# A change to a kernel

A Trainium2 kernel in Tile. Each change is traced through the code before it is run; then its result is given, and at the end why.

## The inputs

From the reference program:

~~~python
kernel_name = 'mk_conv_seq_d2_conv_nchw256_6d8f5b'
~~~

The reference program's inputs, by name, type and shape:

~~~text
x: float32 [4, 256, 64, 64]
L0_conv_wq: float32 [32, 256]
L0_conv_bq: float32 [32]
L0_conv_wk: float32 [32, 256]
L0_conv_bk: float32 [32]
L0_conv_wv: float32 [256, 256]
L0_conv_bv: float32 [256]
L0_conv_gamma: float32 [1]
L1_conv_gn1_w: float32 [256]
L1_conv_gn1_b: float32 [256]
L1_conv_f_w: float32 [96, 256]
L1_conv_f_b: float32 [96]
L1_conv_v_w: float32 [96, 256]
L1_conv_v_b: float32 [96]
L1_conv_proj_w: float32 [256, 96]
L1_conv_proj_b: float32 [256]
L1_conv_sim_alpha: float32 []
L1_conv_sim_beta: float32 []
L1_conv_ls1: float32 [256]
L1_conv_gn2_w: float32 [256]
L1_conv_gn2_b: float32 [256]
L1_conv_mlp_w1: float32 [1024, 256]
L1_conv_mlp_b1: float32 [1024]
L1_conv_mlp_w2: float32 [256, 1024]
L1_conv_mlp_b2: float32 [256]
L1_conv_ls2: float32 [256]
L1_conv_dw_w: float32 [256]
L1_conv_dw_g: float32 [256]
L1_conv_dw_b: float32 [256]
L1_conv_dw_m: float32 [256]
L1_conv_dw_v: float32 [256]
L1_conv_pw_w: float32 [256, 256]
L1_conv_pw_g: float32 [256]
L1_conv_pw_b: float32 [256]
L1_conv_pw_m: float32 [256]
L1_conv_pw_v: float32 [256]
~~~

## The kernel

This version passes the check below. Parts that the changes do not touch are left out, as marked.

~~~python
from contextlib import ExitStack
import concourse.bass as bass
import concourse.tile as tile
from concourse import mybir
from concourse.masks import make_identity
from concourse._compat import with_exitstack
F32 = mybir.dt.float32
AF = mybir.ActivationFunctionType
ALU = mybir.AluOpType
AX = mybir.AxisListType
P = 128
B, C, H, W = 4, 256, 64, 64
N = H * W
KC = C // P
NB = 512
NBLK = N // NB
XT = 1024
D = 32
# ... lines 19 to 25 left out
LEAD, SLOTS = 10, 10
PC = [
    "gn1_w", "gn1_b", "gn2_w", "gn2_b", "ls1", "proj_b", "ls2", "mlp_b2",
# ... lines 29 to 31 left out
NPV = 14
# ... lines 33 to 35 left out
def attention_then_cluster_block(
    ctx: ExitStack,
    tc: tile.TileContext,
    x: bass.AP,
    wqk: bass.AP,
    wv: bass.AP,
    wfv: bass.AP,
    wproj: bass.AP,
    w1: bass.AP,
    w2: bass.AP,
    wpw: bass.AP,
    pc: bass.AP,
    pv: bass.AP,
    bv: bass.AP,
    v_b: bass.AP,
    consts: bass.AP,
    out: bass.AP,
):
    nc = tc.nc
    PSUM = bass.MemoryType.PSUM
    const = ctx.enter_context(tc.tile_pool(name="const", bufs=1))
    big = ctx.enter_context(tc.tile_pool(name="big", bufs=1))
    spool = ctx.enter_context(tc.tile_pool(name="spool", bufs=N // XT + SLOTS))
    swap = ctx.enter_context(tc.tile_pool(name="swap", bufs=1))
    work = ctx.enter_context(tc.tile_pool(name="work", bufs=2))
    small = ctx.enter_context(tc.tile_pool(name="small", bufs=2))
    ps_s = ctx.enter_context(tc.tile_pool(name="ps_s", bufs=2, space=PSUM))
    ps_a = ctx.enter_context(tc.tile_pool(name="ps_a", bufs=1, space=PSUM))
    ps_m = ctx.enter_context(tc.tile_pool(name="ps_m", bufs=2, space=PSUM))
    dram = ctx.enter_context(tc.tile_pool(name="dram", bufs=2, space=bass.MemoryType.DRAM))
    def everywhere(dst, rows, name):
# ... lines 67 to 96 stand in the diff
    nc.gpsimd.memset(pool_w, 0.0)
    nc.sync.dma_start(
        out=pool_w[:, :, :16], in_=consts[:, K_POOL : K_POOL + P].rearrange("p (j s) -> p j s", j=8)
    )
    own_w = {}
    def load_mix(b):
        own_w["mix"] = swap.tile([P, KC, 2, 2 * ED + 32], F32, tag="mix", name=f"mix_{b}")
        for f in range(2):
            nc.sync.dma_start(
                out=own_w["mix"][:, :, f, 16 : 16 + 2 * ED],
                in_=wfv.rearrange("(k p) m -> p k m", p=P),
            )
    load_mix("first")
    fvb = const.tile([P, 2 * ED], F32, name="fvb")
    nc.sync.dma_start(out=fvb[:, ED:], in_=v_b.partition_broadcast(P))
    wproj_s = const.tile([ED + 1, C], F32, name="wproj_s")
    nc.sync.dma_start(out=wproj_s[:ED], in_=wproj)
    ipb = PC.index("proj_b")
    nc.sync.dma_start(out=wproj_s[ED:, :], in_=pc[:, ipb : ipb + 1].rearrange("c o -> o c"))
    wpw_s = loaded("wpw_s", wpw.rearrange("(k p) m -> p k m", p=P), [P, KC, C])
    pw_q = [wpw_s[:, k, h * P : (h + 1) * P] for k in range(KC) for h in range(2)]
    nc.gpsimd.tensor_tensor(pw_q[1], pw_q[1], pw_q[3], ALU.add)
    nc.gpsimd.tensor_scalar(pw_q[3], pw_q[3], -1.0, None, ALU.mult)
    ident = const.tile([P, P], F32, name="ident")
    make_identity(nc, ident)
    ones = const.tile([P, P], F32, name="ones")
    nc.gpsimd.memset(ones, 1.0)
    avg = const.tile([P, P], F32, name="avg")
    nc.gpsimd.memset(avg, 1.0 / P)
# ... lines 126 to 130 left out
    def par(name, k=None):
        i = PC.index(name)
        return pc_s[:, :, i] if k is None else pc_s[:, k, i : i + 1]
    def pvc(name, p=P, off=0):
        i = PV[name] + off
        return pv_s[:p, i : i + 1]
# ... lines 137 to 148 left out
    fb_w = pv_s[:ED, PV["f_b"] : PV["f_b"] + 1].to_broadcast([ED, P])
# ... lines 150 to 158 left out
        _, w_cd, _, w_d = own_w["q"]
        nc.gpsimd.tensor_tensor(w_cd, w_cd, w_d, ALU.add)
        nc.gpsimd.tensor_scalar(w_d, w_d, -1.0, None, ALU.mult)
    def derived():
        for s, e, g, v, m, b_ in (
            (dw_d, dw_e, "dw_g", "dw_v", "dw_m", "dw_b"),
            (pw_s, pw_e, "pw_g", "pw_v", "pw_m", "pw_b"),
        ):
            rsqrt(s, par(v), BN_EPS)
            nc.vector.tensor_tensor(s, s, par(g), ALU.mult)
            nc.vector.tensor_tensor(e, s, par(m), ALU.mult)
            nc.vector.tensor_tensor(e, par(b_), e, ALU.subtract)
        nc.vector.tensor_tensor(dw_d, dw_d, par("dw_w"), ALU.mult)
        nc.vector.tensor_tensor(lsb1, par("ls2"), par("mlp_b2"), ALU.mult)
        nc.vector.tensor_tensor(lsb1, lsb1, dw_d, ALU.mult)
        nc.vector.tensor_tensor(dw_e, dw_e, lsb1, ALU.add)
        nc.vector.tensor_scalar(gbv, gbv, pvc("gamma"), None, ALU.mult)
        nc.vector.tensor_scalar(ab, pv_s[:, PV["alpha"] : PV["alpha"] + 2], 0.5, None, ALU.mult)
        tps = ps_m.tile([P, NB], F32, tag="m", name="wf_p")
        for k in range(KC):
            nc.tensor.transpose(
                tps[:ED, k * P : (k + 1) * P], own_w["mix"][:, k, 0, 16 : 16 + ED], ident
            )
        nc.tensor.matmul(tps[:, C : C + ED], fb_w, ident[:ED, :ED], start=True, stop=True)
        nc.vector.tensor_copy(wf_t, tps[:ED, :C])
        nc.vector.tensor_copy(fvb[:, :ED], tps[:, C : C + ED])
    gab = const.tile([P, 2 * KC], F32, name="gab")
    probe = const.tile([P, 1], F32, name="probe")
    nc.gpsimd.memset(probe, 1.0)
    def table(f):
        nc.scalar.activation(probe, probe, f)
    def group_norm(b, which, stats, fill, meanwhile=lambda: None):
        nm = f"{which}_{b}"
        mv = small.tile([P, 2], F32, tag="mv", name=f"mv_{nm}")
        nc.vector.bn_aggr(mv, stats.rearrange("p i s -> p (i s)"))
# ... lines 194 to 200 stand in the diff
            mv[:, 1:2], dv[:, 0:1], dv[:, 0:1], mv[:, 1:2], ALU.mult, ALU.add
        )
        nc.vector.tensor_scalar(dv[:, 1:2], dv[:, 1:2], -1.0, None, ALU.mult)
        ps2 = ps_a.tile([P, NB], F32, tag="a1", name=f"gnv_{nm}")
        nc.tensor.matmul(ps2[:, 0:1], avg, mv[:, 1:2], start=True, stop=True)
        rstd = small.tile([P, 1], F32, tag="rstd", name=f"rstd_{nm}")
        rsqrt(rstd, ps2[:, 0:1], GN_EPS, meanwhile)
        fill(3 if which == "gn1" else 1)
        if which == "gn2":
            table(AF.Gelu_apprx_tanh)
        ga = small.tile([P, KC], F32, tag="ga", name=f"ga_{nm}")
        gb = small.tile([P, KC], F32, tag="gb", name=f"gb_{nm}")
        nc.vector.tensor_scalar(ga, par(f"{which}_w"), rstd, None, ALU.mult)
        nc.vector.scalar_tensor_tensor(gb, ga, dv[:, 1:2], par(f"{which}_b"), ALU.mult, ALU.add)
        return ga, gb
    def block(tiles, k, nb):
        o = (nb % 2) * NB
        return tiles[nb // 2][:, k, o : o + NB]
    class Parts:
        pass
    def attention(b, xs):
        own = {}
        stats = small.tile([P, 2 * NBLK, 6], F32, tag="stats", name=f"st1_{b}")
        cells = small.tile([P, KC, NBLK, 4], F32, tag="cells", name=f"cells_{b}")
        qs, slots, mxs, accs, tops, rdens, ts = {}, {}, {}, {}, {}, {}, {}
        def k_half(i):
            if i == 0:
                own["k"] = big.tile([P, GRP, P], F32, tag="k", name=f"k_{b}")
            ps = ps_m.tile([P, 2, 2, P], F32, tag="m", name=f"kp_{b}_{i}")
            for t in range(2):
                for k in range(KC):
                    for r in range(RG):
                        nc.tensor.matmul(
                            ps[r * D : (r + 1) * D, t],
                            wqk_s[:, k, 1],
                            xs[2 * i + t][:, k].rearrange("p (g r n) -> p r g n", g=2, r=RG)[:, r],
                            start=(k == 0),
                            stop=(k == KC - 1),
                        )
            nc.scalar.activation(
                own["k"][:, 4 * i : 4 * i + 4, :].rearrange("p (t g) n -> p t g n", t=2),
                ps,
                AF.Identity,
                bias=bqk_s[:, 1:2],
            )
        vps = {}
        def v_half(i):
# ... lines 248 to 251 left out
            o = (i * P) % XT
            for k in range(KC):
                nc.tensor.matmul(
                    vps[0][:, i % 2, :],
                    xs[i * P // XT][:, k, o : o + P],
# ... lines 257 to 265 left out
        def q_four(i):
            ps = ps_m.tile([P, NB], F32, tag="m", name=f"qp_{b}_{i}")
            for k in range(KC):
                for r in range(RG):
                    nc.tensor.matmul(
                        ps[r * D : (r + 1) * D],
                        wqk_s[:, k, 0],
                        block(xs, k, 4 * i + r),
                        start=(k == 0),
                        stop=(k == KC - 1),
                    )
            own["q"] = work.tile([P, NB], F32, tag="q4", bufs=1, name=f"q4_{b}_{i}")
            nc.scalar.activation(own["q"], ps, AF.Identity, bias=bqk_s[:, 0:1])
        def q_block(nb, dma=nc.scalar):
            qs[nb] = work.tile([P, NB], F32, tag="q", name=f"q_{b}_{nb}")
            r = nb % 4
            for g in range(RG):
                dma.dma_start(
                    out=qs[nb][g * D : (g + 1) * D], in_=own["q"][r * D : (r + 1) * D]
                )
        def score(u, hooks=None, later=None):
            nb, g = divmod(u, GRP)
            q_s, k_s = qs[nb], own["k"]
            pool, tag = (swap, "w1") if u % (SLOTS + 1) == SLOTS else (spool, "s")
            s = slots[u] = pool.tile([P, RG, NB], F32, tag=tag, name=f"s_{b}_{u}")
            halves = [
                ps_s.tile([P, 2, NB], F32, tag="s", name=f"sc_{b}_{u}_{h}") for h in range(2)
            ]
            for r in range(RG):
                rows = slice(r * D, (r + 1) * D)
                nc.tensor.matmul(
                    halves[r // 2][:, r % 2, :], k_s[rows, g, :], q_s[rows, :], start=True, stop=True
                )
            if g == 0:
                tops[nb] = work.tile([P, 2, NB], F32, tag="top", bufs=1, name=f"top_{b}_{nb}")
            top = tops[nb]
            if hooks is not None:
                nc.scalar.copy(s[:, 0:2, :], halves[0])
                hooks.append(lambda: nc.scalar.copy(s[:, 2:4, :], halves[1]))
                for h in range(1 if g == 0 else 0, 2):
                    for i in range(2):
                        later.append(
                            lambda h=h, i=i: nc.vector.tensor_tensor(
                                top[:, i], s[:, i] if g == 0 else top[:, i], s[:, 2 * h + i], ALU.max
                            )
                        )
                return
            nc.scalar.copy(s[:, 0:2, :], halves[0])
            if g == 0:
                nc.vector.tensor_tensor(top, halves[1], s[:, 0:2, :], ALU.max)
            else:
                nc.vector.tensor_tensor(top, halves[1], top, ALU.max)
            nc.scalar.copy(s[:, 2:4, :], halves[1])
            if g:
                nc.vector.tensor_tensor(top, halves[0], top, ALU.max)
# ... lines 321 to 323 left out
        def across(nb, tag="w2"):
            top = tops.pop(nb)
# ... lines 326 to 343 left out
        def reduced(src, flipped, low, op):
            nc.vector.transpose(flipped, src)
            nc.vector.tensor_reduce(
                low[:, :16], flipped.rearrange("p (c n) -> p c n", n=D), AX.X, op
            )
            four = low[:D, D : D + 64].rearrange("p (r c) -> p r c", r=4)
            for r in range(4):
                nc.vector.tensor_copy(four[:, r], low[r * D : (r + 1) * D, :16])
            one = low[:D, 3 * D : 4 * D]
            nc.vector.tensor_reduce(
                one[:, :16], low[:D, D : D + 64].rearrange("p (r c) -> p c r", r=4), AX.X, op
            )
            return one
        def rows(one, low, dst, name):
            nc.vector.transpose(low[:D, :D], one)
            everywhere(dst, low[:16, :D], name)
        def highest(nb):
            top = tops.pop(nb)
# ... lines 362 to 401 left out
        def gather(nb):
            acc = accs.pop(nb)
            rdens[nb] = work.tile([P, NB], F32, tag="rden", bufs=1, name=f"rden_{b}_{nb}")
            nc.gpsimd.tensor_tensor(rdens[nb], acc[:, 0], acc[:, 1], ALU.add)
        def clear(nb, av):
            ts[nb] = work.tile([P, KC, NB], F32, tag="t", bufs=1, name=f"t_{b}_{nb}")
            nc.scalar.activation(ts[nb][:, 0], av[0], AF.Identity, scale=pvc("gamma"))
# ... lines 409 to 416 left out
        def add(nb):
            t_s, rden = ts.pop(nb), rdens.pop(nb)
# ... lines 419 to 422 left out
            yb = xs[nb // 2][:, :, o : o + NB]
            nc.gpsimd.tensor_tensor(yb, yb, t_s, ALU.add)
        def seen(nb):
            for c in range(KC):
                nc.vector.bn_stats(stats[:, 2 * nb + c, :], block(xs, c, nb))
        def pooled(nb):
            o = (nb % 2) * NB
            nc.vector.tensor_reduce(
                cells[:, :, nb, :],
                xs[nb // 2][:, :, o : o + NB].rearrange("p k (h a w) -> p k a h w", h=8, a=4),
# ... lines 433 to 435 left out
        units = NBLK * GRP
        half = {}
        def alone():
            k_half(0)
            q_four(0)
            q_block(0, nc.gpsimd)
            q_block(1, nc.gpsimd)
            for i in range(4):
                v_pair(i)
            for u in range(GRP):
                if u == RG - 1:
                    k_half(1)
                hooks, maxima = [], []
                score(u, hooks, maxima)
                for f in hooks + maxima:
# ... lines 451 to 460 left out
            score(GRP)
# ... lines 462 to 465 left out
        at = {(u, 0): u + LEAD for u in range(units - LEAD)}
        if b:
            for i in range(6):
                del at[i, 0]
            at.update({divmod((14 * i + 10) // 5, RG): GRP + i for i in range(8)})
        else:
            for i in range(6):
                del at[i, 0]
            at.update({divmod(3 * i + 2, RG): GRP + 1 + i for i in range(7)})
        def due(u, quarter):
            p = at.get((u, quarter))
            if p is not None:
                score(p)
                if p % GRP == GRP - 1:
                    fold(p // GRP)
        def weighting(ahead, fill, early):
            mb, av = None, None
            biased = {u: (i // KC, i % KC) for i, u in enumerate((3, 4, 5, 6, 20, 28, 36, 44))}
            for u in range(units):
                nb, g = divmod(u, GRP)
                more = nb + 1 < NBLK
                if g == 0:
                    av = [
                        ps_a.tile([P, NB], F32, tag=f"a{c}", name=f"av{c}_{b}_{nb}")
# ... lines 490 to 528 left out
                if u in biased:
                    t, c = biased[u]
                    nc.scalar.activation(
                        xs[t][:, c], xs[t][:, c], AF.Identity, bias=gbv[:, c : c + 1]
                    )
                if u == 2 * GRP + 1:
                    q_four(1)
                if g == 3 and nb + 2 < NBLK:
                    q_block(nb + 2)
                if g == GRP - 1 and more:
                    clear(nb, av)
            nb = NBLK - 1
            table(AF.Sqrt)
            den = ps_m.tile([P, NB], F32, tag="m", name=f"den_{b}_{nb}")
            for j in range(4):
                nc.tensor.matmul(
                    den[j * D : (j + 1) * D, :P],
                    ones[:, :D],
                    rdens[nb][:, j * P : (j + 1) * P],
                    start=True,
                    stop=True,
                )
            fill(2)
            t_s = work.tile([P, KC, NB], F32, tag="t", bufs=1, name=f"t_{b}_{nb}")
            rec = t_s[:, 1, :P]
            nc.vector.reciprocal(rec, den[:, :P])
            inv = ps_m.tile([P, NB], F32, tag="m", name=f"inv_{b}_{nb}")
            for j in range(4):
                nc.tensor.matmul(
                    inv[:, j * P : (j + 1) * P],
                    ident[:, j * D : j * D + 1].to_broadcast([P, P]),
                    rec,
                    start=True,
                    stop=True,
                )
            rden = rdens[nb]
            nc.scalar.copy(rden, inv)
            fill(6)
            for c in range(KC):
                yb = block(xs, c, nb)
                nc.vector.tensor_tensor(t_s[:, c], av[c], rden, ALU.mult)
                nc.vector.scalar_tensor_tensor(
                    yb, t_s[:, c], pvc("gamma"), yb, ALU.mult, ALU.add
                )
            seen(nb)
            return stats, cells, lambda: pooled(nb)
        parts = Parts()
        parts.xs, parts.alone, parts.weighting = xs, alone, weighting
# ... lines 577 to 586 stand in the diff
            rows = cells.rearrange("p k (r two) a -> p k r two a", two=2)
            nc.vector.tensor_tensor(pool, rows[:, :, :, 0], rows[:, :, :, 1], ALU.add)
            nc.vector.tensor_scalar(pool, pool, 1.0 / 256, None, ALU.mult)
        ga, gb = group_norm(b, "gn1", stats, fill, pooling)
        xns, mix = {}, own_w["mix"]
        def norm(nb):
            xns[nb] = xn = work.tile(
                [P, KC, NB], F32, tag=("t", "acc")[nb % 2], bufs=1, name=f"xn1_{b}_{nb}"
            )
            for k in range(KC):
                dst = xn[:, k, :].rearrange("p (f h w) -> p f h w", f=2, h=8)
                src = block(ys, k, nb).rearrange("p (h f w) -> p f h w", h=8, f=2)
                a, s = ga[:, k : k + 1], gb[:, k : k + 1]
                if nb < 2 and k == 0:
                    nc.vector.tensor_scalar(dst, src, a, s, ALU.mult, ALU.add)
                else:
                    nc.scalar.activation(dst, src, AF.Identity, scale=a, bias=s)
        for k in range(KC):
            nc.vector.tensor_scalar(
                pool[:, k], pool[:, k], ga[:, k : k + 1], gb[:, k : k + 1], ALU.mult, ALU.add
            )
        pcen = ps_a.tile([P, NB], F32, tag="a0", name=f"pcen_{b}")
        for k in range(KC):
            nc.tensor.matmul(
                pcen[:ED, :16],
                mix[:, k, 0, 16 : 16 + ED],
                pool[:, k].rearrange("p r a -> p (r a)"),
                start=(k == 0),
                stop=(k == KC - 1),
# ... lines 616 to 641 left out
        fill(1)
        wc = ps_a.tile([P, 4, 64], F32, tag="a1", name=f"wc_{b}")
        lens = ps_a.tile([P, NB], F32, tag="a0", name=f"len_{b}")
# ... lines 645 to 662 left out
        fill(1)
# ... lines 664 to 679 left out
        def similar(f, meanwhile=lambda: None):
# ... lines 681 to 686 left out
            nc.scalar.activation(sg, sg, AF.Tanh, scale=ab[:, 0:1], bias=ab[:, 1:2])
            if f == 0:
                gelu(0)
# ... lines 690 to 707 left out
        def heads(nb):
            fh, o = nb // 4, nb % 4
            f = vf[nb // 2][:, nb % 2, :, :ED]
            (nc.gpsimd if nb < NBLK - 1 else nc.vector).tensor_tensor(f, f, f, ALU.mult)
# ... lines 712 to 717 left out
        for nb in range(NBLK):
            fh, o = nb // 4, nb % 4
            if 1 < nb + 1 < NBLK:
# ... lines 721 to 723 left out
            xn = xns.pop(nb)
            ps = ps_s.tile([P, 2, 2, C], F32, tag="s", name=f"fv_{b}_{nb}")
# ... lines 726 to 752 left out
        agg_p = ps_a.tile([P, NB], F32, tag="a0", name=f"agg_{b}")
# ... lines 754 to 763 left out
        fill(2)
        summed(lambda j, q: pool_w[:, j], True)
        heads(NBLK - 1)
        similar(1, lambda: fill(2))
        gelu(1)
        fill(3)
# ... lines 770 to 775 left out
        cnt_p = ps_a.tile([P, NB], F32, tag="a1", name=f"cnt_{b}")
# ... lines 777 to 791 left out
        def turned(hb):
            tp = ps_s.tile([P, 2, NB], F32, tag="s", name=f"tp_{b}_{hb}")[:, 0, :]
            for j in range(4):
                nc.tensor.transpose(
                    tp[:, j * P : (j + 1) * P],
                    sim[:, 4 * hb + j].rearrange("p q s -> p (q s)"),
                    ident,
                )
            nc.scalar.copy(sim_t[:, hb], tp)
        turned(0)
        aggt = ps_a.tile([P, NB], F32, tag="a1", name=f"aggt_{b}")
        nc.tensor.transpose(aggt[:ED, :P], sums, ident)
        turned(1)
        nc.gpsimd.memset(agg, 0.0)
        nc.gpsimd.memset(agg[ED : ED + 1, :, 16:17], 1.0)
        nc.vector.tensor_tensor(
            agg[:ED, :, :16],
            aggt[:ED, :P].rearrange("p (q s) -> p q s", q=4)[:, :, :16],
            rc[:ED].rearrange("p (q s) -> p q s", q=4),
            ALU.mult,
        )
        gp = ps_a.tile([P, NB], F32, tag="a0", name=f"gp_{b}")
        nc.tensor.matmul(
            gp[:, :C],
            agg[: ED + 1].rearrange("p q s -> p (q s)"),
            wproj_s,
            start=True,
            stop=True,
        )
        g_s = work.tile([P, C], F32, tag="acc", bufs=1, name=f"g_{b}")
        nc.scalar.copy(g_s, gp[:, :C])
        fill(1)
        stats2 = small.tile([P, 2 * NBLK, 6], F32, tag="stats", name=f"st2_{b}")
        pieces = {}
# ... lines 826 to 860 stand in the diff
                        ALU.add,
                    )
                else:
# ... lines 864 to 887 stand in the diff
        ob = out[b].rearrange("(k p) h w -> p k (h w)", p=P)
        held = {}
        def begin():
            held["x"] = spool.tile([P, 2, KC, NB], F32, tag="s", name=f"xl_{b}")
            held["y"] = spool.tile([P, 2, KC, NB], F32, tag="s", name=f"yl_{b}")
            for k in range(KC):
                nc.gpsimd.tensor_copy(held["y"][:, 0, k], y[k])
                nc.scalar.activation(
                    held["x"][:, 0, k],
                    y[k],
                    AF.Identity,
                    scale=gab[:, k : k + 1],
                    bias=gab[:, KC + k : KC + k + 1],
                )
            x = held["x"]
            nc.gpsimd.tensor_tensor(x[:, 1, 0], x[:, 0, 0], x[:, 0, 1], ALU.subtract)
        def hidden(j):
            return held["h", j // 4][:, j % 4]
        def first(j, k):
            if k == 0:
                if j % 4 == 0:
                    held["h", j // 4] = spool.tile([P, 4, NB], F32, tag="s", name=f"hl_{b}_{j}")
                held["p"] = ps_m.tile([P, NB], F32, tag="m", name=f"hlp_{b}_{j}")
            x = held["x"]
            nc.tensor.matmul(
                held["p"],
                own_w["w1"][:, k, j * P : (j + 1) * P],
                x[:, 1, 0] if k and j >= 4 else x[:, 0, k],
                start=(k == 0),
                stop=(k == KC - 1),
            )
            if k:
                nc.scalar.activation(hidden(j), held["p"], AF.Identity, bias=pvc("b1", P, j))
        def gelu(i):
            for j in range(4 * i, 4 * i + 4):
                nc.scalar.activation(hidden(j), hidden(j), AF.Gelu_apprx_tanh)
        def second(j, c):
# ... lines 925 to 933 left out
            if j == HID // P - 1:
                t = work.tile([P, NB], F32, tag=f"w{c}", bufs=1, name=f"tl_{b}_{c}")
                nc.scalar.activation(t, held["a", c], AF.Identity, scale=par("ls2", c))
                nc.gpsimd.tensor_tensor(held["y"][:, 0, c], held["y"][:, 0, c], t, ALU.add)
                nc.scalar.activation(
# ... lines 939 to 941 left out
                    scale=dw_d[:, c : c + 1],
# ... lines 943 to 947 left out
        def last(c, k):
# ... lines 949 to 954 left out
                held["y"][:, 1, 0] if k and c else x[:, 1, k],
                start=(k == 0),
                stop=(k == KC - 1),
            )
            if k:
                nc.scalar.activation(
                    x[:, 0, c],
                    held["p"],
                    AF.Relu,
                    scale=pw_s[:, c : c + 1],
                    bias=pw_e[:, c : c + 1],
                )
                nc.sync.dma_start(out=ob[:, c, nb * NB : (nb + 1) * NB], in_=x[:, 0, c])
        todo = [lambda j=j, k=k: first(j, k) for j in range(8) for k in range(KC)]
        todo += [lambda j=j, c=c: second(j, c) for j in range(8) for c in range(KC)]
        todo += [lambda: None]
        todo += [lambda c=c, k=k: last(c, k) for c in range(KC) for k in range(KC)]
        return begin, todo, gelu
    h_n = HID // P // 2
    def quarters_w2():
        t = own_w["w2"]
        return t[:, :h_n, :P], t[:, h_n:, :P], t[:, :h_n, P:], t[:, h_n:, P:]
    def turn_w2(b, kept):
        a11, _, a21, a22 = quarters_w2()
        w7 = work.tile([P, h_n, P], F32, tag="rden", bufs=1, name=f"w2_7_{b}")
        nc.gpsimd.tensor_tensor(w7, a21, a11, ALU.subtract)
        s1 = work.tile([P, h_n, P], F32, tag="q", name=f"w2_1_{b}") if kept else a21
        nc.gpsimd.tensor_tensor(s1, a21, a22, ALU.subtract)
# ... lines 983 to 989 stand in the diff
        s1_s, s2_s, w7_s = turned
        w_bcd, w_bac, w_abcd = (
            work.tile([P, HID // 2], F32, tag=f"w{i}", bufs=1, name=f"{n}_{b}")
            for i, n in enumerate(("w_bcd", "w_bac", "w_abcd"))
        )
        nc.gpsimd.tensor_tensor(w_abcd, W_CD, W_A, ALU.subtract)
        nc.gpsimd.tensor_tensor(w_bac, w_abcd, W_D, ALU.add)
        nc.gpsimd.tensor_tensor(w_bcd, W_B, w_abcd, ALU.subtract)
        few = swap.tile([P, h_n + 3, P], F32, tag="mix", name=f"w2_3_{b}")
        w3_s, (pw_bcd, pw_bac, pw_abcd) = few[:, :h_n], (few[:, h_n + i] for i in range(3))
        nc.gpsimd.tensor_tensor(w3_s, s2_s, a12_s, ALU.add)
        ga, gb = group_norm(b, "gn2", stats2, fill)
        fill(N)
        ob = out[b].rearrange("(k p) h w -> p k (h w)", p=P)
        pairs = {}
        HB = NB // 2
        def norm(nb, eng):
            pairs[nb] = pr = spool.tile([P, 2, KC, NB], F32, tag="s", name=f"xn2_{b}_{nb}")
            def scaled(k):
                nc.vector.tensor_scalar(
                    pr[:, 0, k, :],
                    block(ys, k, nb),
                    ga[:, k : k + 1],
                    gb[:, k : k + 1],
                    ALU.mult,
                    ALU.add,
                )
            def parts():
                rest = factors(eng, pr[:, 0], pr[:, 1])
                scaled(0)
                if nb == 0:
                    next(rest)
                scaled(1)
                yield
                yield from rest
            rest = parts()
            next(rest)
            return rest
        def quarters(t):
            return t[:, 0, :HB], t[:, 0, HB:], t[:, 1, :HB], t[:, 1, HB:]
        def last(nb, beside, eng):
            zs = pairs.pop(nb)
# ... lines 1032 to 1036 left out
            else:
                two = ps_s.tile([P, 2, NB], F32, tag="s", name=f"pw_{b}_{nb}")
                ps = [two[:, c, :] for c in range(KC)]
            for c in range(KC):
                for k in range(KC):
                    nc.tensor.matmul(
                        ps[c],
                        pw_q[2 * k + c],
                        zs[:, 0, 1] if k and c else zs[:, 1, k],
                        start=(k == 0),
                        stop=(k == KC - 1),
                    )
            for c in range(KC):
                rectified(c, zs[:, 0, c], ps[c])
                leave(nb, c, zs[:, 0, c])
        def rectified(c, o_s, src):
            nc.scalar.activation(
                o_s, src, AF.Relu, scale=pw_s[:, c : c + 1], bias=pw_e[:, c : c + 1]
            )
        def leave(nb, c, o_s):
            nc.sync.dma_start(out=ob[:, c, nb * NB : (nb + 1) * NB], in_=o_s)
        def factors(eng, src, dst):
            e, f, g, h = quarters(src)
            t2, t4, t3, _ = quarters(dst)
            yield eng.tensor_tensor(f, f, e, ALU.subtract)
            yield eng.tensor_tensor(t2, h, f, ALU.subtract)
            yield eng.tensor_tensor(t3, e, t2, ALU.subtract)
            yield eng.tensor_tensor(t4, t2, g, ALU.subtract)
        def left_factors():
            yield nc.gpsimd.tensor_tensor(pw_abcd, pw_q[1], pw_q[0], ALU.subtract)
            yield nc.gpsimd.tensor_tensor(pw_bac, pw_abcd, pw_q[3], ALU.add)
# ... lines 1068 to 1075 stand in the diff
            for i, c in ((0, 0), (1, 0), (1, 1), (0, 1)):
                jj = j + h_n * i
                yield nc.tensor.matmul(
                    acc[c],
                    w2_s[:, jj, c * P : (c + 1) * P],
                    hs[:, i],
                    start=(j == 0 and i == c),
                    stop=(j == h_n - 1 and i != c),
                )
        def second_by_seven(nb, acc, hs, j, own, ahead):
            h1, h2, h3, h4 = quarters(hs)
            one, end = j == 0, j == h_n - 1
            x, y, z, w = acc
            def q(bank, half, a, t, start=False, stop=False):
                return nc.tensor.matmul(
                    bank[:, half * HB : (half + 1) * HB], a[:, j], t, start=start, stop=stop
                )
            if j == 1:
                next(own, None)
            yield q(x, 1, w3_s, h4, one)
            nc.gpsimd.tensor_tensor(h4, h2, h4, ALU.add)
            nc.gpsimd.tensor_tensor(h2, h2, h1, ALU.subtract)
            yield q(x, 0, a12_s, h3, stop=end)
            yield q(y, 0, a11_s, h1, one, end)
            nc.gpsimd.tensor_tensor(h1, h1, h4, ALU.subtract)
            nc.gpsimd.tensor_tensor(h3, h1, h3, ALU.add)
            if end:
                early(nb, acc)
            if j == 1:
# ... lines 1105 to 1113 left out
        def early(nb, acc):
            yb = block(ys, 0, nb)
            nc.scalar.copy(quarters(pairs[nb][:, 1])[0], acc[1][:, :HB])
            nc.vector.scalar_tensor_tensor(yb, acc[0], par("ls2", 0), yb, ALU.mult, ALU.add)
        def first(nb, j, todo, slots, meanwhile=lambda: None):
            hs = work.tile([P, 2, NB], F32, tag=("t", "acc")[j % 2], bufs=1, name=f"hs_{b}_{nb}_{j}")
            def gelu(i, src):
# ... lines 1121 to 1126 left out
            seven(f"{nb}_{j}", ws, pairs[nb][:, 0], pairs[nb][:, 1], quarters(hs), gelu, todo, slots, meanwhile)
            return hs
        def pointwise(nb):
            zs = pairs.pop(nb)
# ... lines 1131 to 1139 left out
        def seven(n, ws, src, sums, dst, act, todo, slots, meanwhile=lambda: None):
# ... lines 1141 to 1144 left out
            def banks(i):
                return ps_s.tile([P, 2, NB], F32, tag="s", name=f"h{i}_{b}_{n}")
            def plus(dst, ps, term):
                nc.vector.tensor_tensor(dst, ps, term, ALU.add)
                if drips:
                    drips.pop(0)()
# ... lines 1151 to 1186 left out
        def finish(nb, acc):
            def relu(c):
                nc.scalar.activation(
                    pairs[nb][:, 1, c, :],
                    block(ys, c, nb),
                    AF.Relu,
                    scale=dw_d[:, c : c + 1],
                    bias=dw_e[:, c : c + 1],
                )
            def scaled(y, term, c):
                nc.vector.scalar_tensor_tensor(y, term, par("ls2", c), y, ALU.mult, ALU.add)
            if len(acc) == KC:
                for c in range(KC):
                    scaled(block(ys, c, nb), acc[c], c)
                    relu(c)
                return
            _, _, z, w = acc
            p7, p5, p6, p4 = (t[:, i * HB : (i + 1) * HB] for t in (z, w) for i in range(2))
            own = pairs[nb][:, 1]
            d1, d2, d3, d4 = quarters(own)
            y0, y1 = block(ys, 0, nb), block(ys, 1, nb)
            nc.vector.tensor_tensor(d4, p6, d1, ALU.add)
            nc.vector.tensor_tensor(d3, p7, d4, ALU.add)
            nc.vector.tensor_tensor(d2, p5, d4, ALU.add)
            scaled(y1[:, HB:], p5, 1)
            scaled(y1[:, :HB], p4, 1)
            drips.append(lambda: scaled(y0, own[:, 0], 0))
            drips.extend([lambda: None] * 3)
            drips.append(
                lambda: scaled(
                    y1.rearrange("p (x n) -> p x n", x=2),
                    d3.unsqueeze(1).to_broadcast([P, 2, HB]),
                    1,
                )
# ... lines 1221 to 1227 stand in the diff
        def rest():
            if maxima:
# ... lines 1230 to 1236 stand in the diff
        for nb in range(blocks):
            end = nb == blocks - 1
            for j in range(4):
                if j > 1:
                    rest()
                pw = (lambda: last(nb - 1, True, nc.gpsimd)) if end and j == 2 else lambda: None
                hs = first(nb, j, todo, slots, pw)
                if j > 1:
                    rest()
                if j == 0:
                    if nb:
                        rectify = finish(nb - 1, acc)
                    acc = [
                        ps_a.tile([P, NB], F32, tag=f"a{c}", name=f"mo{c}_{b}_{nb}")
                        for c in range(KC)
                    ]
                    if not end:
                        acc += [
                            ps_m.tile([P, NB], F32, tag="m", name=f"mo{c}_{b}_{nb}")
                            for c in range(2, 4)
                        ]
                    elif nxt:
                        nc.sync.dma_start(
                            out=a21_s, in_=w2.rearrange("(k p) m -> p k m", p=P)[:, :h_n, P:]
                        )
                        nxt.q_block(1, nc.sync)
                elif j == 1:
                    assert not drips and not hooks
                    if nb:
# ... lines 1266 to 1274 left out
                scored = nxt and (nb, j) in at
                if scored:
                    copies = []
                    nxt.score(at[nb, j], copies, maxima)
                    copies.pop()()
# ... lines 1280 to 1289 left out
        for _ in range(2):
            next(todo)
        if nxt:
            while maxima:
                rest()
            nxt.fold(0)
            nxt.maximum()
        table(AF.Exp)
        for _ in todo:
            pass
        if nxt:
            nxt.first()
        finish(blocks - 1, acc)
        if nxt:
            nxt.exps(0)
        last(blocks - 1, False, nc.vector)
        if blocks < NBLK:
            y = []
            for k in range(KC):
                y.append(work.tile([P, NB], F32, tag=f"w{k}", bufs=1, name=f"y_{b}_{k}"))
                nc.gpsimd.tensor_copy(y[k], block(ys, k, NBLK - 1))
            nc.gpsimd.tensor_copy(gab[:, :KC], ga)
            nc.gpsimd.tensor_copy(gab[:, KC:], gb)
            return late_block(b, y, gab)
    def filler(todo):
        def fill(n):
            for _ in range(min(n, len(todo))):
                todo.pop(0)()
        return fill
    with tc.manual_schedule():
        here = attention(0, xs0)
        here.alone()
        late = None
        for b in range(B):
            xs1, begun = [], []
            nxt = attention(b + 1, xs1) if b + 1 < B else None
            def ahead():
                if nxt and len(xs1) < N // XT:
                    xs1.append(load_x(b + 1, len(xs1)))
                elif late and not begun:
                    begun.append(begin())
            begin, todo, gelu = late or (None, list(nxt.projections) if nxt else [], lambda i: None)
# ... lines 1332 to 1339 stand in the diff
    f = np.float32
    def T(a):
        return np.ascontiguousarray(np.asarray(a).T)
    l0 = {k[len("L0_conv_") :]: np.asarray(v) for k, v in i.items() if k.startswith("L0_conv_")}
    l1 = {k[len("L1_conv_") :]: np.asarray(v) for k, v in i.items() if k.startswith("L1_conv_")}
    wqk = np.zeros((C, 2, P), f)
    pv = np.zeros((P, NPV), f)
    for r in (0, 64):
        wqk[:, 0, r : r + D] = l0["wq"].T
        wqk[:, 1, r : r + D] = l0["wk"].T
        pv[r : r + D, PV["bq"]] = l0["bq"]
        pv[r : r + D, PV["bk"]] = l0["bk"]
        pv[r + D, PV["bk"]] = 1.0
    pv[:, 0:8] = l1["mlp_b1"].reshape(HID // P, P).T
    pv[:ED, PV["f_b"]] = l1["f_b"]
    pv[:, PV["alpha"]] = l1["sim_alpha"]
    pv[:, PV["beta"]] = l1["sim_beta"]
    pv[:, PV["gamma"]] = l0["gamma"][0]
    cst = np.zeros((P, NK), f)
    head = np.arange(ED) // HD
    h4 = (head[:, None] == np.arange(HEADS)[None, :]).astype(f)
    cst[:ED, K_H4 : K_H4 + HEADS] = h4
    cst[:ED, K_H64 : K_H64 + 64] = np.tile(np.repeat(h4, 4, axis=1), (1, 4))
    cst[:ED, K_BD : K_BD + ED] = head[:, None] == head[None, :]
    pw = (np.arange(P) % 32) // 16
    ph = (np.arange(32) % 8) // 4
    m = 2 * ph[None, :] + pw[:, None]
    pool = (m[:, :, None, None] == np.arange(4)) / f(256)
    cst[:, K_POOL : K_POOL + NB] = np.broadcast_to(pool, (P, 32, HEADS, 4)).reshape(P, NB)
    return {
        "x": np.ascontiguousarray(i["x"]),
        "wqk": wqk,
# ... lines 1372 to 1378 left out
        "pv": pv,
# ... lines 1380 to 1383 left out
def kernel(**inputs):
# ... lines 1385 to 1388 left out
    for name, a in _laid_out(inputs).items():
        arrays[f"in_{name}"] = a
        args.append(
            nc.dram_tensor(f"in_{name}", a.shape, mybir.dt.from_np(a.dtype), kind="ExternalInput").ap()
        )
    args.append(nc.dram_tensor("out_0", (B, C, H, W), F32, kind="ExternalOutput").ap())
# ... lines 1395 to 1398 left out
~~~

## The check

Each version is built for the chip and then run in the instruction-level simulator with its race detector on. The run must end, and the outputs must be finite and agree with the reference within bounds. A version can fail by a data race, a semaphore race, a deadlock, NaN or inf, wrong values, a read of memory that it has not written, or a refusal by the build. The simulator fills memory that was never written with NaN and refuses most reads of bytes that still belong to an earlier tile. Tile gives a tile its slot at its first write; tiles of one tag take their slots in the order in which the code first writes them, while other ready work may be reordered; a deadlock over slots is found when the kernel is built.

## Change 1, to the kernel above

~~~diff
--- before.py
+++ after.py
@@ -67,30 +67,31 @@
         d = dram.tile([NB], F32, tag="row", name=f"row_{name}")
         nc.sync.dma_start(out=d.rearrange("(a b) -> a b", b=D), in_=rows)
         nc.sync.dma_start(out=dst, in_=d.partition_broadcast(P))
-    def load_x(b, t):
+    def load_x(b, t, dma=nc.sync):
         xb = x[b].rearrange("(k p) h w -> p k (h w)", p=P)
         xt = spool.tile([P, KC, XT], F32, tag="s", name=f"x_{b}_{t}")
         for k in range(KC):
-            nc.sync.dma_start(out=xt[:, k, :], in_=xb[:, k, t * XT : (t + 1) * XT])
+            dma.dma_start(out=xt[:, k, :], in_=xb[:, k, t * XT : (t + 1) * XT])
         return xt
     def loaded(name, ap, shape):
         t = const.tile(shape, F32, name=name)
         nc.sync.dma_start(out=t, in_=ap)
         return t
+    xs0 = [load_x(0, 0)]
     wqk_s = const.tile([P, KC, 2, D], F32, name="wqk_s")
     for k in range(KC):
-        nc.sync.dma_start(out=wqk_s[:, k], in_=wqk[k * P : (k + 1) * P, :, :D])
-    pv_s = loaded("pv_s", pv, [P, NPV])
+        nc.scalar.dma_start(out=wqk_s[:, k], in_=wqk[k * P : (k + 1) * P, :, :D])
     bqk_s = const.tile([P, 2], F32, name="bqk_s")
+    xs0.append(load_x(0, 1, nc.scalar))
     for r in range(RG):
-        nc.sync.dma_start(
+        nc.scalar.dma_start(
             out=bqk_s[r * D : (r + 1) * D, :], in_=pv[:D, PV["bq"] : PV["bq"] + 2]
         )
-    xs0 = [load_x(0, t) for t in range(2)]
     wv_s = loaded("wv_s", wv.rearrange("(k p) m -> p k m", p=P), [P, KC, C])
     gbv = const.tile([P, KC], F32, name="gbv")
     nc.sync.dma_start(out=gbv, in_=bv.rearrange("(k p) -> p k", p=P))
     xs0 += [load_x(0, t) for t in range(2, N // XT)]
+    pv_s = loaded("pv_s", pv, [P, NPV])
     pc_s = loaded("pc_s", pc.rearrange("(k p) n -> p k n", p=P), [P, KC, len(PC)])
     h64 = loaded("h64", consts[:, K_H64:K_BD], [P, 64])
     pool_w = const.tile([P, 8, 32], F32, name="pool_w")
@@ -194,7 +195,7 @@
         ps1 = ps_a.tile([P, NB], F32, tag="a0", name=f"gnm_{nm}")
         nc.tensor.matmul(ps1[:, 0:1], left, mv[:, 0:1], start=True, stop=True)
         nc.tensor.matmul(ps1[:, 1:2], avg, mv[:, 0:1], start=True, stop=True)
-        fill(1)
+        fill(1 if which == "gn1" else 2)
         dv = small.tile([P, 2], F32, tag="dv", name=f"dv_{nm}")
         nc.vector.tensor_copy(dv, ps1[:, 0:2])
         nc.vector.scalar_tensor_tensor(
@@ -577,10 +578,11 @@
         parts.score, parts.fold, parts.q_block = score, fold, q_block
         parts.maximum, parts.first, parts.exps = maximum, first, exps
         parts.projections = [lambda i=i: v_half(i) for i in range(N // P)]
-        parts.projections[26:26] = [lambda: k_half(0), lambda: q_four(0), lambda: k_half(1)]
+        parts.projections[26:26] = [lambda: k_half(1)]
+        parts.projections[16:16] = [lambda: k_half(0), lambda: q_four(0)]
         return parts
     h64_q = h64[:ED].rearrange("p (q h m) -> p q h m", q=4, h=HEADS)
-    def cluster(b, ys, stats, cells, rest, fill, gelu):
+    def cluster(b, ys, stats, cells, rest, fill, gelu, nxt, maxima):
         pool = small.tile([P, KC, 4, 4], F32, tag="pool", bufs=1, name=f"pool_{b}")
         def pooling():
             rest()
@@ -826,35 +828,24 @@
         def seen(hb, c):
             for q in range(4):
                 nc.vector.bn_stats(stats2[:, 4 * q + 2 * hb + c, :], pieces[hb, c, q])
-        def products(hb, c, qs):
-            if c == 0:
-                two = [
-                    ps_s.tile([P, 2, NB], F32, tag="s", name=f"op_{b}_{hb}_{c}_{f}")
-                    for f in range(2)
-                ]
-                ops = {q: two[q // 2][:, q % 2, :] for q in qs}
-            else:
-                ops = {
-                    q: ps_a.tile([P, NB], F32, tag=f"a{q % 2}", name=f"op_{b}_{hb}_{c}_{q}")
-                    for q in qs
-                }
-            for q in qs:
+        def products(*jobs):
+            for (hb, c, q), bank in jobs:
                 rows = slice(q * 32, (q + 1) * 32)
                 nc.tensor.matmul(
-                    ops[q],
+                    bank,
                     g_s[rows, c * P : (c + 1) * P],
                     sim_t[rows, hb, :],
                     start=True,
                     stop=True,
                 )
-            for q in qs:
+            for (hb, c, q), bank in jobs:
                 y = pieces[hb, c, q] = ys[2 * (q // 2) + hb][:, c, :].rearrange(
                     "p (h f w) -> p f h w", h=16, f=2
                 )[:, q % 2]
                 if c == 0:
                     nc.vector.scalar_tensor_tensor(
                         y,
-                        ops[q].rearrange("p (h w) -> p h w", h=16),
+                        bank.rearrange("p (h w) -> p h w", h=16),
                         par("ls1", c),
                         y,
                         ALU.mult,
@@ -864,24 +855,34 @@
                     add = work.tile(
                         [P, NB], F32, tag=f"w{(4 * hb + q) % 3}", bufs=1, name=f"cl_{b}_{hb}_{q}"
                     )
-                    nc.scalar.activation(add, ops[q], AF.Identity, scale=par("ls1", c))
+                    nc.scalar.activation(add, bank, AF.Identity, scale=par("ls1", c))
                     nc.gpsimd.tensor_tensor(
                         y, add.rearrange("p (h w) -> p h w", h=16), y, ALU.add
                     )
-        products(0, 0, range(4))
-        products(0, 1, (0, 1))
+        def pair(hb, c, q):
+            two = ps_s.tile([P, 2, NB], F32, tag="s", name=f"op_{b}_{hb}_{c}_{q}")
+            return [((hb, c, q + i), two[:, i, :]) for i in range(2)]
+        def single(hb, c, q):
+            return (hb, c, q), ps_a.tile(
+                [P, NB], F32, tag=f"a{q % 2}", name=f"op_{b}_{hb}_{c}_{q}"
+            )
+        products(*pair(0, 0, 0), *pair(0, 0, 2), single(0, 1, 0), single(0, 1, 1))
         seen(0, 0)
         fill(2)
-        products(0, 1, (2, 3))
+        products(single(0, 1, 2), single(0, 1, 3), *pair(1, 0, 0), *pair(1, 0, 2))
         fill(2)
-        products(1, 0, range(4))
-        products(1, 1, (0, 1))
-        fill(2)
-        products(1, 1, (2, 3))
+        products(single(1, 1, 0), single(1, 1, 1), *pair(1, 1, 2))
         seen(0, 1)
         seen(1, 0)
         seen(1, 1)
-        fill(5)
+        if not nxt:
+            fill(6)
+            return stats2
+        nxt.q_block(0, nc.sync)
+        fill(4)
+        copies = []
+        nxt.score(0, copies, maxima)
+        copies.pop()()
         return stats2
     def late_block(b, y, gab):
         nb = NBLK - 1
@@ -983,7 +984,7 @@
         s2 = work.tile([P, h_n, P], F32, tag="q", name=f"w2_2_{b}")
         nc.gpsimd.tensor_tensor(s2, s1, a11, ALU.subtract)
         return s1, s2, w7
-    def mlp(b, ys, stats2, fill, nxt, blocks, turned):
+    def mlp(b, ys, stats2, fill, nxt, blocks, turned, maxima):
         W_A, W_CD, W_B, W_D = own_w["q"]
         w2_s = own_w["w2"]
         a11_s, a12_s, a21_s, a22_s = quarters_w2()
@@ -1068,8 +1069,6 @@
             yield nc.gpsimd.tensor_tensor(pw_bcd, pw_q[2], pw_abcd, ALU.subtract)
         for _ in norm(0, nc.vector):
             pass
-        if nxt:
-            nxt.q_block(0, nc.sync)
         def product(out, w, j, x):
             nc.tensor.matmul(out, w[:, j * P : (j + 1) * P], x, start=True, stop=True)
         def second(nb, acc, hs, j):
@@ -1221,7 +1220,7 @@
             )
             hooks.append(lambda: relu(0))
             return lambda: relu(1)
-        hooks, drips, maxima = [], [], []
+        hooks, drips = [], []
         def hook():
             while hooks:
                 hooks.pop(0)()
@@ -1230,7 +1229,7 @@
                 maxima.pop(0)()
         acc, todo, slots = None, iter(()), (0,) * 4
         own = ahead = iter(())
-        at = {(u, 3): u for u in range(7)} | {(7, 2): 7}
+        at = {(u, 3): u for u in range(1, 7)} | {(7, 2): 7}
         if blocks < NBLK:
             at |= {(6, 1): 6, (6, 2): 7}
             del at[6, 3]
@@ -1332,8 +1331,9 @@
             fill = filler(todo)
             stats, cells, rest = here.weighting(ahead, fill, (lambda: None) if b else derived)
             turned = turn_w2(b, not nxt)
-            stats2 = cluster(b, here.xs, stats, cells, rest, fill, gelu)
-            late = mlp(b, here.xs, stats2, fill, nxt, NBLK - (b == B - 2), turned)
+            maxima = []
+            stats2 = cluster(b, here.xs, stats, cells, rest, fill, gelu, nxt, maxima)
+            late = mlp(b, here.xs, stats2, fill, nxt, NBLK - (b == B - 2), turned, maxima)
             here = nxt
 def _laid_out(i):
     import numpy as np
~~~

### Trace

1. Hunks in order.
 - Loads: `load_x` takes a queue. x tile 0 goes first on sync. `wqk_s`, x tile 1 and `bqk_s` go on scalar. `pv_s` moves after the x tiles.
 - `group_norm`: `fill(2)` for gn2.
 - `projections`: k_half(0) and q_four(0) move to index 16; k_half(1) stays after v_half(25).
 - `products`: jobs with explicit banks, in `ps_s` pairs and `ps_a` singles.
 - Cluster end: q_block(0) and score(0) move here from `mlp`. `maxima` becomes a shared list, and `at` loses (0,3).

2. Loads. Does anything read a name before it exists? `load_x` and `loaded` are defined above `xs0`. `bqk_s` reads the DRAM argument `pv`, not `pv_s`. The first printed uses of `pv_s` are `pvc` and `fb_w`, both after the new load. The x tiles are still written in the order 0, 1, 2, 3 in tag "s". The Trainium skill names SP and ACT as the queues of the hardware descriptor path for plain copies, so `nc.scalar.dma_start` is legal. Each reader waits on the tile's own dependency, so a different completion order between queues exposes nothing.

3. Projection order. The list has 32 v entries (N / P = 32). The insertion at 26 runs first, then the one at 16. The result is v0..v15, k_half(0), q_four(0), v16..v25, k_half(1), v26..v31, 35 in all. k_half(0) reads xs[0] and xs[1] (2*i+t), and q_four(0) reads blocks 0..3, the same two tiles. v8..v15 already needed xs[1], so no list index runs short. k_half(1) needs xs[3], which v24 uses before it. v entries share a bank as `vps[0][:, i % 2, :]`, and both insertions fall on even indices, so no pair is split.

4. Is q_four(0) done when `nxt.q_block(0, nc.sync)` reads `own["q"]`? Printed fills are: weighting 2+6 = 8, gn1 1+3 = 12, two fill(1) = 14, fill(2) = 16, similar(1) 2 = 18, fill(3) = 21, fill(1) = 22, and two fill(2) = 26. q_four(0) is pop 18, so `own["q"]` exists. After fill(4) the count is 30. score(0) reads `own["k"]` group 0, written by k_half(0) at pop 17. The old printed fills add up to 35 by the end of gn2, the whole old list. The new ones reach 33, and `fill(N)` takes the last two. Unseen fills could only raise the count before q_block.

5. Can an earlier k or q4 write collide? `big` "k" and "q4" have one slot each. The current batch's k is last read by its scores, all finished in weighting; its q4 is last read by q_block(7), at nb = 5. Both precede pop 17, so the new writes wait only for earlier instructions. Whether an unprinted cluster tile shares tag "k" or "q4" stands in lines left out; printed cluster tiles do not. This remains an unknown rather than a finding.

6. Late block, b = 3, where nxt is None. It has 32+1+4 = 37 entries. gelu(0) needs 8 pops and gelu(1) needs 16; fills before them are unchanged. The cluster ends at 26+6 = 32 (old 33), and the first gn2 fill brings both to 34. second(7, c) writes w0 and w1 at pops 31 and 32, after all `add` tiles are issued.

7. `products`, first call: pairs (0,0,0) and (0,0,2) take both `ps_s` slots, four banks for q = 0..3. The singles take a0 and a1, whose previous tiles gp and aggt are read earlier by `g_s` and `agg`. Six matmuls go to six banks. The rows are `q*32`, four row tiles. The Trainium skill warns that different row tiles writing one bank at the same time collide; here every job has its own bank, each within 512 fp32.
 The second call reuses a0, a1 and both pairs. Each new first write waits for the DVE or ACT read printed in the first call, which is earlier in program order on every engine. The third call uses a0, a1 and one pair in the same way. No evacuation is deferred past the matmul that needs its bank, so no cycle arises.

8. Job coverage. hb 0 c 0: q 0..3 in call one. hb 0 c 1: 0,1 in call one and 2,3 in call two. hb 1 c 0: call two. hb 1 c 1: 0,1 as singles and 2,3 from the pair in call three. That is all 16 pieces. `seen(0, 0)` follows call one, the other three follow call three, and the index `4*q + 2*hb + c` covers 0..15. `single` returns a tuple and `pair` a starred list, so the unpack `(hb, c, q), bank` fits both.

9. score(0) in the cluster. `halves` take both `ps_s` slots after call three. Its first copy is issued inside score, and `copies.pop()()` issues the second at once, so gn2 and `mlp` find `ps_s` releasable. The four row tiles go to four banks. `slots[0]` takes one of 14 "s" slots: 4 current x, 4 next x, 1 score, then pairs[0] makes 10. By (0,3) the holding equals the old one.

10. `qs[0]` in tag "q", two slots: `turn_w2` places s2 alone when nxt exists (`kept` false), leaving the second. q_block(1) comes only in the end block, as before.

11. `maxima`. For g = 0, score appends two lambdas that write top[:, 0] and top[:, 1] from s. `rest` runs at j > 1, so they are popped at nb = 0, j = 2, before score(1) at (1,3) appends four that read top. The old assert covers drips and hooks only. `del at[6, 3]` still finds its key in range(1, 7). The drain before `fold(0)` remains. With nxt None the list is empty. Every value folded into top is therefore complete before `fold`.

12. gn2 `fill(2)` runs while ps1 holds a0. With nxt it normally pops two v entries; with late it pops entries 33 and 34. The bank of `last` is unprinted, but the old fill(1) there also popped entry 34.

13. Forecast: a pass. The riskiest new access is q_block(0) reading `own["q"]` early, closed by the 16:16 insertion, which puts q_four(0) at pop 18 of 26. The residual risk is an unseen sharing of the one-slot "k" or "q4" tags, which could deadlock in the build.

Verdict before the run: it passes the check (chance of passing: 70 in 100).

### Result

The version passed the check.

## Why change 1 passed

A near version deadlocked:

~~~text
DeadlockException: Deadlock detected!
Tile tl_2_0_14672 (needed by I-14673, InstActivation from kernel.py::937) is waiting for a slot of tag 'w0' of pool 'work' (bufs=1); all of that tag's slots are held by w_bcd_3_14658.
If the tiles on a line above must be live at the same time, raise bufs= for their tag or give some of them another tag.
  line 1395, in kernel: with tile.TileContext(nc) as tc:
~~~

From that version to this one:

~~~diff
--- before.py
+++ after.py
@@ -877,5 +877,5 @@
         seen(1, 1)
         if not nxt:
-            fill(4)
+            fill(6)
             return stats2
         nxt.q_block(0, nc.sync)
~~~

The riskiest place is the late block at b = 3. `second(7, c)` writes `tl` in one-slot tags w0 and w1, and `mlp` then writes `w_bcd` and `w_bac` in those tags before it calls `group_norm(b, "gn2", stats2, fill)`.

The printed fills reach 22 before the new `products` calls, 26 after their two `fill(2)`, and 32 after the closing `fill(6)`. In the late list `second(7, 0)` is pop 31 and `second(7, 1)` is pop 32, so both tiles are written just before `mlp` starts. The kernel before the change reached 33 there.

With `fill(4)` the count stops at 30, and pops 31 and 32 move into gn2's `fill(2)`, behind `w_bcd`. The message says so: `tl_2_0` waits for w0, held by `w_bcd_3`. Likely the readers that would release `w_bcd_3` stand behind that write in program order; they are in lines left out.

The deciding rule, that a tile takes its slot at its first write, is stated with the check; the message shows the slot still held by `w_bcd_3`. Tile finds the deadlock while building, so no program reaches a chip.

The trace in hindsight. Step 6 decided it: it put the `tl` writes at pops 31 and 32 and the cluster's end at 32. It noted only "after all `add` tiles are issued"; the bound that matters, before `w_bcd` and `w_bac` take w0 and w1, went untested, with no pop to spare. Steps 4 and 6 counted printed fills only. The near message agrees with that count: a total of 30 leaves pop 31, which writes `tl_2_0`, as the next entry, with pop 32 for `tl_2_1` behind it. The pass settles the build doubts of steps 5 and 13 over tags "k" and "q4". Step 12's unprinted bank did no harm in this run.

To carry over. When a change moves or trims `fill` counts in a deferred work list, count the pop that first writes each one-slot tag, and check that it comes before the next phase writes a long-lived tile in that tag as well as after the earlier tiles.
